# A change to a kernel

A Trainium2 kernel in raw Bass. Each change is traced through the code before it is run; then its result is given, and at the end why.

## The inputs

From the reference program:

~~~python
kernel_name = 'mk_conv_preact_d2_conv_nhwc128_r4_c935c3'
~~~

The reference program's inputs, by name, type and shape:

~~~text
x: float32 [16, 32, 32, 32]
L0_conv_ln_w: float32 [32]
L0_conv_ln_b: float32 [32]
L0_conv_Wq: float32 [32, 128]
L0_conv_Wk: float32 [32, 128]
L0_conv_Wv: float32 [32, 128]
L0_conv_Wg: float32 [32, 128]
L0_conv_bg: float32 [128]
L0_conv_Wo: float32 [128, 32]
L0_conv_bo: float32 [32]
L1_conv_alpha_in: float32 [1]
L1_conv_beta_in: float32 [1]
L1_conv_W_la: float32 [32, 32]
L1_conv_b_la: float32 [32]
L1_conv_W_ga: float32 [32, 32]
L1_conv_b_ga: float32 [32]
L1_conv_W_lb: float32 [32, 32]
L1_conv_b_lb: float32 [32]
L1_conv_W_gb: float32 [32, 32]
L1_conv_b_gb: float32 [32]
L1_conv_alpha_o: float32 [1]
L1_conv_beta_o: float32 [1]
L1_conv_W_go: float32 [32, 32]
L1_conv_b_go: float32 [32]
L1_conv_W_lo: float32 [32, 32]
L1_conv_b_lo: float32 [32]
~~~

## The kernel

This version passes the check below. Parts that the changes do not touch are left out, as marked.

~~~python
import concourse.bass as bass
from concourse import mybir
from contextlib import ExitStack
f32 = mybir.dt.float32
f16 = mybir.dt.float16
bf16 = mybir.dt.bfloat16
ACT = mybir.ActivationFunctionType
ALU = mybir.AluOpType
AX = mybir.AxisListType
N, L, D, H, C = 16, 32, 32, 8, 16
A2, A4 = 4, 8
SB = 4
NS = L // SB
QS = SB * A4
COLS = QS * N
HP = H // 2
EPS = 1e-5
HI, LO = 0, 1
def build(nc, x, ln_w, ln_b, Wq, Wk, Wv, Wg, bg, Wo, bo, al_in, be_in, W_la, b_la, W_ga, b_ga,
          W_lb, b_lb, W_gb, b_gb, al_o, be_o, W_go, b_go, W_lo, b_lo, out):
    ctx = ExitStack()
    with ctx:
        def sb(name, shape, dt=f32):
            return ctx.enter_context(nc.sbuf_tensor(name, shape, dt))
        sem_names = {}
        def sem(name):
            s = ctx.enter_context(nc.semaphore(name))
            sem_names[name] = s
            return s
        x_tok = sb("x_tok", [128, A2, L, D])
        xT = sb("xT", [128, NS * COLS])
        zc = sb("zc", [128, 2, A2, SB, D])
        sq = sb("sq", [128, 1024])
# ... lines 34 to 39 left out
        S_sb = sb("S_sb", [128, QS, A2, N])
# ... lines 41 to 44 left out
        th = sb("th", [128, 2, HP, COLS])
# ... lines 46 to 51 left out
        seqsum = sb("seqsum", [128, 128])
# ... lines 53 to 58 left out
        wqTm = S_sb[:, 0:16].rearrange("p q a n -> p (q a n)").rearrange("p (h m) -> p h m", h=H)
# ... lines 60 to 64 left out
        wo_in = sb("wo_in", [128, HP, D])
        a2mask = sb("a2mask", [128, A2])
        Wo_h = sb("Wo_h", [128, HP, A2, D])
        bg_in = sb("bg_in", [128, HP])
        bg_h = sb("bg_h", [128, HP])
# ... lines 70 to 72 left out
        gn_part = sb("gn_part", [128, 2, D, A2])
        gn_sum = sb("gn_sum", [128, 2, D])
        gn_mv = sb("gn_mv", [128, 2, D])
        gn_tmp = sb("gn_tmp", [128, 3, D])
# ... lines 77 to 85 left out
        st1 = sb("st1", [128, 2, NS, N])
# ... lines 87 to 91 left out
        Wlo_bd = sb("Wlo_bd", [128, A2, D])
        b1_in = sb("b1_in", [128, 2, 2, D])
        b1_r = sb("b1_r", [128, 2, 2, 2, D])
        b1_s = sb("b1_s", [128, 3, 2, 2, D], bf16)
# ... lines 96 to 106 stand in the diff
               for v in (zc[:, :, :, :, :].rearrange("p k a b d -> p (k a b d)"), sq[:, :])]
        a_buf = [u_sb[:, 2 * k:2 * k + 2].rearrange("p h q i -> p (h q i)")
                 .rearrange("p (i c) -> p i c", c=D) for k in (0, 1)]
        b_buf = [u_sb[:, 4 + 2 * k:6 + 2 * k].rearrange("p h q i -> p (h q i)")
                 .rearrange("p (i c) -> p i c", c=D) for k in (0, 1)]
        x_perm = u_sb[:, :, :, :].rearrange("p h q i -> p (h q i)").rearrange("p (b e d) -> p b e d", b=L, e=A2)
        bbd = [PP[:, :, :, :].rearrange("p k q m -> p (k q m)").bitcast(f32)
               .rearrange("p (n j c) -> p n j c", n=4, j=L), x_tok[:, :, :, :]]
        gt = [S_sb[:, 4 * k:4 * k + 4].rearrange("p q a n -> p (q a n)")
              .rearrange("p (a m c) -> p a m c", a=A2, m=2) for k in range(3)]
        x1_nfb = xT[:, :].rearrange("p (b f n) -> p b n f", f=A4, n=N)
        k_sb = og[:, :, :].rearrange("p h c -> p (h c)")
        kT = th[:, :, :, :].rearrange("p k h c -> p (k h c)")
# ... lines 120 to 123 left out
        unit = lambda v, u: half_n(v.rearrange("p (b n f) -> p b n f", n=N, f=A4), u).rearrange("p b n f -> p b (n f)")
        kT_bnf = kT.rearrange("p (f n b) -> p b n f", f=A4, n=N)
        bank_lo = lambda u: PS[(7, 0, 3, 4, 5, 6, 7, 0)[UNITS.index(u)]]
        out_tok = u_sb[:, :, :, :].rearrange("p h q i -> p (h q i)").rearrange("p (a b d) -> p a b d", a=A2, b=L)
        zn_dram = nc.dram_tensor("zn_dram", [N, A4, NS, A2, D * SB * 2], f16, kind="Internal").ap()
        k_dram = nc.dram_tensor("k_dram", [D, A4, A2, N * L], f32, kind="Internal").ap()
        PS = [ctx.enter_context(nc.psum_tensor(f"PS{i}", [128, 512], f32)) for i in range(8)]
# ... lines 131 to 135 left out
        x_in = [sem(f"x_in{i}") for i in range(A2)]
        wts_in = sem("wts_in")
        wts2_in = sem("wts2_in")
        zeros_w = sem("zeros_w")
        zeros_z = sem("zeros_z")
# ... lines 141 to 146 stand in the diff
        wT_mm = sem("wT_mm")
        wprep = sem("wprep")
        wprep_a = sem("wprep_a")
        zeros_w2 = sem("zeros_w2")
# ... lines 151 to 189 left out
        g2_ok = sem("g2_ok")
        g2_mm = sem("g2_mm")
        bbd_z = sem("bbd_z")
        z1_m = [sem("z1_m0"), sem("z1_m1")]
        z1_h = sem("z1_h")
        z1_l = [sem("z1_l0"), sem("z1_l1")]
# ... lines 196 to 206 left out
        k_ok = sem("k_ok")
# ... lines 208 to 224 left out
        def wait_zn(engine, j):
            if isinstance(j, int) and j == 0:
                engine.wait_ge(ln_0, LZ)
            else:
                engine.wait_ge(ln_z, LZ * j)
# ... lines 230 to 254 left out
        def k_store(engine, g):
            engine.wait_ge(k_cp, 2 * g + 2)
# ... lines 257 to 260 left out
        def k_load(engine, g):
            engine.wait_ge(k_st[g % 2], 16 * (g // 2 + 1))
# ... lines 263 to 266 left out
        def _(sp):
            for e in range(A2):
                sp.dma_start(x_tok[:, e].rearrange("p b d -> p (b d)"), x_src[:, e]).then_inc(x_in[e], 16)
# ... lines 270 to 277 left out
            for r in range(2):
                rows = slice(64 * r, 64 * r + 64)
                sp.dma_start(wo_in[rows].rearrange("p k d -> p (k d)"),
                             Wo[r].unsqueeze(0).to_broadcast([A2, C, HP * D])).then_inc(wts_in, 16)
                sp.dma_start(bg_in[rows], bg[r].unsqueeze(0).to_broadcast([A2, C, HP])).then_inc(wts_in, 16)
# ... lines 283 to 290 left out
            for k, b in ((Bgo, b_go), (Blo, b_lo)):
                sp.dma_start(col[:, k:k + 1], b.unsqueeze(0).to_broadcast([A2, D]).unsqueeze(2)).then_inc(wts2_in, 16)
            for k, v in ((Ain, al_in), (Bin, be_in), (Aout, al_o), (Bout, be_o)):
                sp.dma_start(col[:, k:k + 1], v.partition_broadcast(128)).then_inc(wts2_in, 16)
# ... lines 295 to 329 left out
        def pool_ln_front(pool, j, par):
# ... lines 331 to 333 left out
            nc.gpsimd.tensor_tensor(z, x_tok[:, :, bass.ds(j * SB, SB), :],
                                    bcast(bcast(gn_r[:, :], 1, SB), 1, A2), ALU.mult).then_inc(ln_z, 1)
            pool.wait_ge(ln_z, LZ * (j - 1) + 1)
            zf = zc[:, par].rearrange("p e b d -> p (e b) d")
            nc.gpsimd.tensor_tensor(zf, zf, bcast(gn_sh[:, :], 1, A2 * SB), ALU.add).then_inc(ln_z, 1)
        def pool_ln_back(pool, j, par):
# ... lines 340 to 343 left out
            nc.gpsimd.tensor_tensor(zf, zf, bcast(ln_rs[:, par], 2, D), ALU.mult).then_inc(ln_z, 1)
            pool.wait_ge(ln_z, LZ * (j - 1) + 4)
            nc.gpsimd.tensor_tensor(zf, zf, bcast(w_bc[:, :], 1, A2 * SB), ALU.mult).then_inc(ln_z, 1)
            pool.wait_ge(ln_z, LZ * (j - 1) + 5)
            nc.gpsimd.tensor_tensor(zf, zf, bcast(b_bc[:, :], 1, A2 * SB), ALU.add).then_inc(ln_z, 1)
        def pool_ln_low(pool, j, par):
            pool.wait_ge(ln_a, j + 1)
            hl = zn_tok[:, par].rearrange("p e d b k -> p e b d k")
            nc.gpsimd.tensor_tensor(hl[:, :, :, :, LO], zc[:, par], hl[:, :, :, :, HI], ALU.subtract).then_inc(ln_z, 1)
        def pool_norm(pool, m, ks):
            pool.wait_ge(p_rec, 2 * m + ks[0] // 2 + 1)
            for k in ks:
                P = S_sb[:, 8 * k:8 * k + 8].rearrange("p q a n -> p (q a) n")
                nc.gpsimd.tensor_tensor(P, P, bcast(rden[:, 32 * k:32 * k + 32], 2, N), ALU.mult).then_inc(p_nrm, 1)
        def p_low(engine, ops, m, ks):
            for k in ks:
                P = S_sb[:, 8 * k:8 * k + 8].rearrange("p q a n -> p q (a n)")
                engine.wait_ge(p_hi, 4 * m + k + 1)
                ops.tensor_tensor(P2[:, 8 * k:8 * k + 8, LO], P, P2[:, 8 * k:8 * k + 8, HI],
                                  ALU.subtract).then_inc(p_lo, 1)
        def pool_sqx(pool, s):
            pool.wait_ge(x1_ok, s + 1)
            v = xT[:, bass.ds(s * COLS, COLS)]
            nc.gpsimd.tensor_tensor(sqx[:, :], v, v, ALU.mult).then_inc(x1_sq, 1)
        def pool_period(pool, j, par, tail=True, LN=True, stats=True):
            if LN and not (isinstance(j, int) and j == 0):
# ... lines 370 to 378 left out
            own = tail and not (isinstance(j, int) and j == 1)
# ... lines 380 to 385 left out
        def z1_norm(engine, ops, g, done):
            for n in range(4 * g, 4 * g + 4):
                ops.tensor_scalar(z1f[g % 2][:, :, n % 4], xT[:, :].rearrange("p (b f n) -> p f b n", f=A4, n=N)[:, :, :, n],
                                  g2[:, 10, n:n + 1], g2[:, 11, n:n + 1], ALU.mult, ALU.add).then_inc(done, 1)
        def z1_low(engine, ops, g, done):
# ... lines 391 to 397 stand in the diff
            zeros = lambda v: nc.gpsimd.memset(v, 0.0)
            zeros(B1[:, :, :, :, :].rearrange("p k e m d -> p (k e m d)").bitcast(f32))
            zeros(W1_bd[:, :, :, :, :, :].rearrange("p l k e m d -> p (l k e m d)").bitcast(f32))
            zeros(Wgo_bd[:, :, :, :].rearrange("p l e d -> p (l e d)").bitcast(f32))
            zeros(Wlo_bd[:, :, :].rearrange("p e d -> p (e d)"))
            nc.gpsimd.memset(ones_bf[:, :], 1.0)
            nc.gpsimd.memset(ones_col[:, :], 1.0)
            nc.gpsimd.memset(allsum[:, 0], 1.0 / (A2 * N * D))
            nc.gpsimd.memset(allsum[:, 1], 1.0 / (N * L * L * D)).then_inc(zeros_w2, 1)
        @block.gpsimd
        def _(pool):
            nc.gpsimd.memset(minus_half[:, :], -0.5).then_inc(zeros_z, 1)
            seq = seqsum[:, :].rearrange("p (n f) -> p n f", f=A4)
            chn = chsum[:, :].rearrange("p (e c) -> p e c", c=D)
            nc.gpsimd.memset(ident[:, :], 0.0).then_inc(zeros_z, 1)
            nc.gpsimd.memset(seqsum[:, :], 1.0 / (L * L)).then_inc(zeros_z, 1)
# ... lines 414 to 418 left out
            nc.gpsimd.affine_select(out=seq, in_=seq, compare_op=ALU.is_ge, fill=0.0, base=0,
                                    pattern=[[-A4, N], [0, A4]], channel_multiplier=1).then_inc(zeros_z, 1)
# ... lines 421 to 423 left out
            nc.gpsimd.affine_select(out=seq, in_=seq, compare_op=ALU.is_ge, fill=0.0, base=A4 - 1,
                                    pattern=[[A4, N], [0, A4]], channel_multiplier=-1).then_inc(zeros_z, 1)
            nc.gpsimd.affine_select(out=headmask[:, :], in_=headmask[:, :], compare_op=ALU.is_ge, fill=0.0, base=C - 1,
                                    pattern=[[C, H]], channel_multiplier=-1).then_inc(zeros_z, 1)
            for k in range(A2):
                if k:
                    pool.wait_ge(zeros_z, 10 + k)
# ... lines 431 to 443 stand in the diff
                for i in range(2):
                    pool_period(pool, 2 * it + 3 + i, 1 - i)
            for j in range(NS - 1, NS + 2):
                pool_period(pool, j, j % 2, tail=j <= NS, LN=j < NS - 1)
            nc.gpsimd.memset(bbd[1].rearrange("p n j c -> p (n j c)"), 0.0).then_inc(bbd_z, 1)
            pool.wait_ge(u_mm, 8 * NS)
            nc.gpsimd.memset(bbd[0].rearrange("p n j c -> p (n j c)"), 0.0).then_inc(bbd_z, 1)
            pool.wait_ge(g2_ok, 15)
            z1_norm(pool, nc.gpsimd, 1, z1_m[1])
            pool.wait_ge(z1_l[0], 2)
            z1_norm(pool, nc.gpsimd, 2, z1_m[1])
            pool.wait_ge(z1_l[0], 3)
            z1_norm(pool, nc.gpsimd, 3, z1_m[1])
# ... lines 457 to 463 stand in the diff
                v = half_n(x2.rearrange("p (b n f) -> p b n f", n=N, f=A4), u)
                nc.gpsimd.tensor_tensor(v, v, half_n(x1_nfb, u), ALU.add).then_inc(x2_ok[0], 1)
        def act_ln_square(act, j, par):
            act.wait_ge(ln_v, LV * j + 2)
            nc.scalar.activation(sq[:, 0:512], zc[:, par].rearrange("p e b d -> p (e b d)"),
                                 ACT.Square).then_inc(ln_q, 1)
        def act_ln_high(act, j, par, half):
            if isinstance(j, int) and j == 0:
# ... lines 472 to 474 left out
            if not isinstance(j, int) or j >= 2:
                act.wait_ge(zn_st[par], 16 * half)
            nc.scalar.copy(zn_tok[:, par].rearrange("p e d b k -> p e b d k")[:, :, :, :, HI],
                           zc[:, par]).then_inc(ln_a, 1)
        def act_znT(act, j):
            if isinstance(j, int) and j in (1, 2):
                act.wait_ge(zbd_ld, 64 * j)
            act.wait_ge(zT_mm, j + 1)
            src = bank_w[:, :].bitcast(f16).rearrange("p (k n f) -> p k f n", f=A4, n=N)
            dst = znT[:, :, :].rearrange("p k c -> p (k c)").rearrange("p (k f n) -> p k f n", f=A4, n=N)
            nc.scalar.copy(dst, src).then_inc(zT_ok, 1)
        def j_is_late(j):
            return not isinstance(j, int) or j >= 3
        def act_weights(act):
            for g in range(A2):
                rows = slice(D * g, D * g + D)
                nc.scalar.copy(Wv_bd[rows, :, g], wv_in[rows]).then_inc(wprep_a, 1)
            act.wait_ge(wT_mm, 4)
            nc.scalar.mul(w12_f[:, 64:128], PS[6][:, 64:128], 0.5)
            nc.scalar.copy(w12_f[:, 0:64], PS[6][:, 0:64])
            nc.scalar.copy(w12_f[:, 128:192], PS[6][:, 128:192]).then_inc(wprep_a, 1)
        def act_period(act, j, par, half, tail=True, B=True, A=True, LN=True):
            s, m = j - 2, j - 1
            early = isinstance(j, int) and j < 2
            def u_copies(ks):
                for k in ks:
                    act.wait_ge(u_mm, 8 * s + k + 1)
                    nc.scalar.copy(u_sb[:, :, 4 * k:4 * k + 4].rearrange("p h q i -> p q h i"),
                                   bank_u(k)[:, :].rearrange("p (q h i) -> p q h i", q=4, h=H)).then_inc(u_ok, 1)
            def p_high(ks):
                for k in ks:
# ... lines 506 to 508 left out
                    nc.scalar.copy(P2[:, 8 * k:8 * k + 8, HI],
                                   S_sb[:, 8 * k:8 * k + 8].rearrange("p q a n -> p q (a n)")).then_inc(p_hi, 1)
            def t_high(hs):
                for h in hs:
                    act.wait_ge(t_mm, H * j + h + 1)
                    nc.scalar.copy(t_sb[:, HI, :, h], bank_tg(h)[:, :].rearrange("p (q i) -> p q i", i=N)).then_inc(t_hi, 1)
# ... lines 515 to 519 left out
            def gates(ks):
                for k in ks:
                    act.wait_ge(g_mm, HP * j + k + 1)
                    nc.scalar.activation(th[:, par, k], bank_tg(H + k)[:, :], ACT.Tanh, bias=bg_h[:, k:k + 1],
                                         scale=0.5).then_inc(g_th, 1)
# ... lines 525 to 579 left out
                exps((2, 3))
                gates((3,))
        @block.scalar
        def _(act):
            act.wait_ge(zeros_z, 1)
# ... lines 585 to 593 stand in the diff
                nc.scalar.copy(xT[:, COLS * i:COLS * i + COLS].rearrange("p (b f n) -> p b f n", f=A4, n=N),
# ... lines 595 to 601 stand in the diff
            act.wait_ge(wT_mm, 2)
            for g in range(A2):
                rows = slice(D * g, D * g + D)
                nc.scalar.mul(A_bd[rows, HI, :, g], PS[1][rows, 0:256].rearrange("p (h d) -> p h d", h=H),
# ... lines 606 to 611 left out
            for i in range(4, NS):
# ... lines 613 to 617 left out
            for g in range(A2):
                rows = slice(D * g, D * g + D)
                nc.scalar.copy(Wg_bd[rows, HI, :, g], wg_in[rows]).then_inc(wprep_a, 1)
# ... lines 621 to 625 left out
            for j in range(NS - 1, NS + 2):
                act_period(act, j, j % 2, j // 2, tail=j <= NS, A=j < NS, LN=j < NS - 1)
            nc.scalar.activation(scrap[:, 0:1], minus_half[:, 0:1], ACT.Sqrt, scale=-1.0)
            act.wait_ge(x1_ok, NS)
            act.wait_ge(x1_st, 2 * (NS - 1))
            nc.scalar.activation(sqx[:, :], xT[:, (NS - 1) * COLS:], ACT.Square).then_inc(x1_sq, 1)
            act.wait_ge(g2_ok, 12)
# ... lines 633 to 647 stand in the diff
                        z1_high((2, 6, 13).index(A4 * g + f) + 1)
                    i = A4 * g + f
                    act.wait_ge(pj_mm, i + 1)
                    if i >= 3:
                        act.wait_ge(pj_ok, 2 * (i - 2))
                    nc.scalar.activation(gt[i % 3].rearrange("p a m c -> p (a m c)"), PS[i % 3][:, 0:256],
                                         ACT.Tanh, scale=0.5).then_inc(pj_th, 1)
            def k_copies(g):
                if g == 0:
                    act.wait_ge(z1_l[1], 2)
                for h in range(2):
# ... lines 659 to 663 left out
                    nc.scalar.activation(dst.rearrange("p c m -> p (c m)"), PS[3 + i % 4][:, :], ACT.Identity,
                                         accum_out=ksum[:, 0, i:i + 1]).then_inc(k_cp, 1)
                    nc.scalar.activation(sq[:, 512 * h:512 * h + 512], PS[3 + i % 4][:, :], ACT.Square,
# ... lines 667 to 674 left out
            act.wait_ge(g2_ok, 9)
            def out_gates(js):
                for j in js:
                    act.wait_ge(go_mm, j + 1)
                    nc.scalar.activation(tg[:, 512 * j:512 * j + 512], PS[j % 3][:, :], ACT.Tanh,
                                         bias=col[:, BGH:BGH + 1], scale=0.5).then_inc(go_th, 1)
# ... lines 681 to 687 stand in the diff
                                     ACT.Identity, bias=col[:, CV:CV + 1], scale=col[:, KS:KS + 1]).then_inc(lo_s, 1)
            for i in range(0, NS, 2):
                act.wait_ge(x2_mm, i + 1)
                nc.scalar.copy(out_tok[:, :, SB * i:SB * i + SB].rearrange("p e b d -> p b e d"),
                               PS[1 + i % 3][:, :].rearrange("p (b e d) -> p b e d", b=SB, e=A2)).then_inc(x2_cp[0], 1)
        def dve_ln_centre(dve, j, par):
            z = zc[:, par].rearrange("p e b d -> p (e b) d")
            if isinstance(j, int) and j == 0:
# ... lines 696 to 698 left out
            nc.vector.tensor_reduce(ln_mu[:, par], z, op=ALU.add, axis=AX.X).then_inc(ln_v, 1)
            dve.wait_ge(ln_v, LV * j + 1)
            nc.vector.scalar_tensor_tensor(out=z, in0=bcast(ln_mu[:, par], 2, D), scalar=-1.0 / D, in1=z,
                                           op0=ALU.mult, op1=ALU.add).then_inc(ln_v, 1)
        def dve_ln_rstd(dve, j, par):
            dve.wait_ge(ln_q, j + 1)
            nc.vector.tensor_reduce(ln_var[:, par], sq[:, 0:512].rearrange("p (t d) -> p t d", d=D), op=ALU.add,
                                    axis=AX.X).then_inc(ln_v, 1)
            dve.wait_ge(ln_v, LV * j + 3)
            nc.vector.tensor_scalar(ln_ve[:, par], ln_var[:, par], 1.0 / D, EPS, ALU.mult, ALU.add).then_inc(ln_v, 1)
        def dve_sums(dve, m, ks):
            for k in ks:
                dve.wait_ge(s_exp, 4 * m + k + 1)
                nc.vector.tensor_reduce(sums[:, 32 * k:32 * k + 32], S_sb[:, 8 * k:8 * k + 8]
                                        .rearrange("p q a n -> p (q a) n"), op=ALU.add, axis=AX.X).then_inc(p_sum, 1)
        def dve_stats(dve, s):
            dve.wait_ge(x1_ok, s + 1)
            nc.vector.tensor_reduce(st1[:, 0, bass.ds(s, 1)].rearrange("p s n -> p (s n)"),
                                    xT[:, bass.ds(s * COLS, COLS)].rearrange("p (q n) -> p n q", n=N),
                                    op=ALU.add, axis=AX.X).then_inc(x1_st, 1)
            dve.wait_ge(x1_sq, s + 1)
            nc.vector.tensor_reduce(st1[:, 1, bass.ds(s, 1)].rearrange("p s n -> p (s n)"),
                                    sqx[:, :].rearrange("p (q n) -> p n q", n=N),
                                    op=ALU.add, axis=AX.X).then_inc(x1_st, 1)
        def dve_reciprocal(dve, m, half):
            dve.wait_ge(p_sum, 4 * m + 2 * half + 2)
            if not isinstance(m, int) or m >= 1:
                dve.wait_ge(p_nrm, 4 * m)
            nc.vector.reciprocal(rden[:, 64 * half:64 * half + 64], sums[:, 64 * half:64 * half + 64]).then_inc(p_rec, 1)
        def dve_period(dve, j, par, tail=True, B=True, A=True, LN=True, stats=True):
# ... lines 729 to 748 left out
            def gate_o(ks):
                for k in ks:
                    dve.wait_ge(o_mm, HP * s + k + 1)
                    dve.wait_ge(g_th, HP * s + k + 1)
                    nc.vector.scalar_tensor_tensor(out=og[:, k], in0=th[:, par, k], scalar=1.0, in1=bank_b(k)[:, :],
                                                   op0=ALU.add, op1=ALU.mult).then_inc(o_ok, 1)
            for h in range(H if A else 0):
# ... lines 756 to 758 left out
                nc.vector.tensor_tensor(t_sb[:, LO, :, h], bank_tg(h)[:, :].rearrange("p (q i) -> p q i", i=N),
                                        t_sb[:, HI, :, h], ALU.subtract).then_inc(t_lo, 1)
# ... lines 761 to 767 left out
            for k in range(4 if A else 0):
                S = bank_s(k)[:, :].rearrange("p (r n) -> p r n", n=N)
                dve.wait_ge(s_mm, 4 * j + k + 1)
                nc.vector.tensor_reduce(nmax[:, k % 2], S, op=ALU.max, axis=AX.X).then_inc(s_max, 1)
# ... lines 772 to 774 left out
                nc.vector.tensor_tensor(S_sb[:, 8 * k:8 * k + 8].rearrange("p q a n -> p (q a) n"), S,
                                        bcast(nmax[:, k % 2], 2, N), ALU.subtract).then_inc(s_sub, 1)
# ... lines 777 to 780 left out
            if B:
                dve.wait_ge(w_mm, s + 1)
                v = xT[:, bass.ds(s * COLS, COLS)]
                nc.vector.scalar_tensor_tensor(out=v, in0=bank_w[:, :], scalar=bo_col[:, 0:1], in1=v,
                                               op0=ALU.add, op1=ALU.add).then_inc(x1_ok, 1)
        WP1 = 3 + 3 + 4 + 4
        WPREP2 = 16 + 12 + 1 + 5 + 3
        def dve_weights2(dve):
            dve.wait_ge(zeros_w2, 1)
            dve.wait_ge(wprep_a, 14)
            for g in range(A2):
                rows = slice(D * g, D * g + D)
                for kind in range(2):
                    nc.vector.tensor_copy(W1_bd[rows, HI, kind, g].rearrange("p m d -> p (m d)"),
                                          w12_f[rows, 64 * kind:64 * kind + 64]).then_inc(wprep2, 1)
                nc.vector.tensor_copy(Wgo_bd[rows, HI, g], w12_f[rows, 128:160]).then_inc(wprep2, 1)
                nc.vector.tensor_copy(Wlo_bd[rows, g], w12_f[rows, 160:192]).then_inc(wprep2, 1)
            dve.wait_ge(wprep2, 16)
            for g in range(A2):
                rows = slice(D * g, D * g + D)
                for kind in range(2):
                    nc.vector.tensor_tensor(W1_bd[rows, LO, kind, g].rearrange("p m d -> p (m d)"),
                                            w12_f[rows, 64 * kind:64 * kind + 64],
                                            W1_bd[rows, HI, kind, g].rearrange("p m d -> p (m d)"),
                                            ALU.subtract).then_inc(wprep2, 1)
                nc.vector.tensor_tensor(Wgo_bd[rows, LO, g], w12_f[rows, 128:160], Wgo_bd[rows, HI, g],
                                        ALU.subtract).then_inc(wprep2, 1)
        def dve_biases2(dve):
            dve.wait_ge(wts2_in, WTS2)
            nc.vector.tensor_scalar(b1_in[:, 1], b1_in[:, 1], 0.5, None, ALU.mult).then_inc(wprep2, 1)
            n = 16 + 12 + 1
            rest = b1_in[:, :, :, :]
            for r in range(3):
# ... lines 814 to 817 left out
                if r < 2:
                    nc.vector.tensor_tensor(b1_r[:, r], rest, b1_s[:, r], ALU.subtract).then_inc(wprep2, 1)
                    n += 1
                    rest = b1_r[:, r]
            for r in range(3):
                row = slice(32 * r, 32 * r + 1)
# ... lines 824 to 827 left out
            return nc.vector.memset(v, 0.0)
        @block.vector
        def _(dve):
            zero(A_bd[:, :, :, :, :].rearrange("p k h e d -> p (k h e d)").bitcast(f32))
# ... lines 832 to 847 stand in the diff
            dve.wait_ge(wprep, 1)
            dve.wait_ge(zeros_z, NZ_MASKS)
            nc.vector.tensor_tensor(wqTm, bcast(wqT[:, :, :].rearrange("p e d -> p (e d)"), 1, H),
# ... lines 851 to 862 stand in the diff
                                           op0=ALU.mult, op1=ALU.mult).then_inc(gn_ok, 1)
            zf = zc[:, 0].rearrange("p e b d -> p (e b) d")
# ... lines 865 to 871 stand in the diff
            for g in range(A2):
                rows = slice(D * g, D * g + D)
                nc.vector.scalar_tensor_tensor(out=A_bd[rows, LO, :, g], in0=PS[1][rows, 0:256]
                                               .rearrange("p (h d) -> p h d", h=H), scalar=0.25,
                                               in1=A_bd[rows, HI, :, g], op0=ALU.mult,
                                               op1=ALU.subtract).then_inc(wprep, 1)
# ... lines 878 to 881 left out
            for n, by in ((4, bcast(ln_rs[:, 0], 2, D)), (5, bcast(w_bc[:, :], 1, A2 * SB))):
                nc.vector.tensor_tensor(zf, zf, by, ALU.mult).then_inc(ln_0, 1)
                dve.wait_ge(ln_0, n)
            nc.vector.tensor_tensor(zf, zf, bcast(b_bc[:, :], 1, A2 * SB), ALU.add).then_inc(ln_0, 1)
# ... lines 886 to 888 left out
            nc.vector.tensor_tensor(hl[:, :, :, :, LO], zc[:, 0], hl[:, :, :, :, HI], ALU.subtract).then_inc(ln_0, 1)
            nc.vector.tensor_tensor(a2mask[:, :], headmask[:, 0:A2], headmask[:, A2:H], ALU.add).then_inc(wprep, 1)
            dve.wait_ge(wprep, 8)
            nc.vector.tensor_scalar(a2mask[:, :], a2mask[:, :], 0.5, None, ALU.mult).then_inc(wprep, 1)
            dve.wait_ge(wts_in, WTS)
            dve.wait_ge(wprep, 9)
            nc.vector.tensor_tensor(Wo_h[:, :, :, :], bcast(wo_in[:, :, :], 2, A2),
                                    bcast(bcast(a2mask[:, :], 2, D), 1, HP), ALU.mult).then_inc(wprep, 1)
            dve_ln_rstd(dve, 1, 1)
            dve.wait_ge(wprep_a, 9)
            for g in range(A2):
                rows = slice(D * g, D * g + D)
                nc.vector.tensor_tensor(Wg_bd[rows, LO, :, g], wg_in[rows], Wg_bd[rows, HI, :, g],
                                        ALU.subtract).then_inc(wprep, 1)
# ... lines 903 to 907 left out
            for j in range(NS - 1, NS + 2):
                dve_period(dve, j, j % 2, tail=j <= NS, A=j < NS, LN=j < NS - 1)
            dve_stats(dve, NS - 1)
            def step(n, ins):
                ins.then_inc(g2_ok, 1)
                dve.wait_ge(g2_ok, n)
            dve.wait_ge(x1_st, 2 * NS)
            step(1, nc.vector.tensor_reduce(g2[:, 0:2], st1[:, :, :, :].rearrange("p k s n -> p k n s"),
                                            op=ALU.add, axis=AX.X))
            dve.wait_ge(g2_mm, 1)
            step(2, nc.vector.tensor_copy(g2[:, 2:4].rearrange("p k n -> p (k n)"), PS[0][:, 0:2 * N]))
            step(3, nc.vector.tensor_tensor(g2[:, 4], g2[:, 2], g2[:, 2], ALU.mult))
            step(4, nc.vector.tensor_tensor(g2[:, 8], g2[:, 3], g2[:, 4], ALU.subtract))
            step(5, nc.vector.tensor_scalar(g2[:, 5], g2[:, 8], EPS, None, ALU.add))
            step(6, nc.vector.reciprocal(g2[:, 7], g2[:, 5]))
            step(7, nc.vector.tensor_tensor(g2[:, 9], g2[:, 8], g2[:, 7], ALU.mult))
            step(8, nc.vector.tensor_reduce(col[:, V:V + 1], g2[:, 9], op=ALU.add, axis=AX.X))
            nc.vector.tensor_scalar(col[:, BGH:BGH + 1], col[:, Bgo:Bgo + 1], 0.5, None, ALU.mult).then_inc(g2_ok, 1)
            dve.wait_ge(g2_mm, 2)
            step(10, nc.vector.tensor_scalar(col[:, RV:RV + 1], PS[1][:, 0:1], EPS, None, ALU.add))
            step(11, nc.vector.reciprocal(col[:, T0:T0 + 1], col[:, RV:RV + 1]))
            step(12, nc.vector.tensor_scalar(g2[:, 5], g2[:, 7], col[:, T0:T0 + 1], None, ALU.mult))
            dve.wait_ge(rsq, 2)
            step(13, nc.vector.tensor_scalar(g2[:, 10], g2[:, 6], col[:, Ain:Ain + 1], None, ALU.mult))
            step(14, nc.vector.scalar_tensor_tensor(out=g2[:, 4], in0=g2[:, 2], scalar=-1.0, in1=g2[:, 10],
                                                    op0=ALU.mult, op1=ALU.mult))
            step(15, nc.vector.tensor_scalar(g2[:, 11], g2[:, 4], col[:, Bin:Bin + 1], None, ALU.add))
            z1_norm(dve, nc.vector, 0, z1_m[0])
# ... lines 936 to 941 stand in the diff
                    dve.wait_ge(k_mm, 2 * (g - 1))
                    dve.wait_ge(bbd_ld[g % 2], 64 * (g // 2))
                dve.wait_ge(pj_th, i + 1)
                lin = PS[i % 3][:, 256:512].rearrange("p (a m c) -> p a m c", a=A2, m=2)
                for m, dst in ((0, a_buf), (1, b_buf)):
                    nc.vector.scalar_tensor_tensor(out=dst[g % 2][:, A2 * f:A2 * f + A2], in0=gt[i % 3][:, :, m],
                                                   scalar=1.0, in1=lin[:, :, m], op0=ALU.add,
                                                   op1=ALU.mult).then_inc(pj_ok, 1)
                if i == 2:
                    z1_low(dve, nc.vector, 1, z1_l[0])
            def kstep(n, ins):
                ins.then_inc(k_ok, 1)
                dve.wait_ge(k_ok, n)
            dve.wait_ge(k_cp, 8)
            dve.wait_ge(k_sq, 8)
# ... lines 957 to 974 stand in the diff
                nc.vector.scalar_tensor_tensor(out=unit(x2, u), in0=unit(tg, u), scalar=1.0, in1=unit(x2, u),
                                               op0=ALU.add, op1=ALU.mult).then_inc(lo_g, 1)
                if u not in POOL_UNITS:
                    dve.wait_ge(lo_g, i + 1)
                    v = half_n(x2.rearrange("p (b n f) -> p b n f", n=N, f=A4), u)
                    nc.vector.tensor_tensor(v, v, half_n(x1_nfb, u), ALU.add).then_inc(x2_ok[1], 1)
            for i in range(1, NS, 2):
# ... lines 982 to 985 left out
        def mm(o, l, r, start=True, stop=True):
            return nc.tensor.matmul(o, l, r, start=start, stop=stop)
        def split_mm(o, wt, mv):
            mm(o, wt[HI], mv[HI], True, False)
            mm(o, wt[LO], mv[HI], False, False)
            return mm(o, wt[HI], mv[LO], False, True)
        def pe_znT(pe, j, par):
            wait_zn(pe, j)
            if not isinstance(j, int) or j >= 3:
# ... lines 995 to 997 left out
            for k in (HI, LO):
# ... lines 999 to 1002 left out
        def pe_t(pe, j, hs=range(H)):
            if hs[0] == 0:
                pe.wait_ge(zT_ok, j + 1)
            for h in hs:
                if h >= 3:
                    pe.wait_ge(t_lo, H * j + h - 2)
                elif not isinstance(j, int) or j >= 1:
                    pe.wait_ge(g_th, HP * (j - 1) + h + 2)
                split_mm(bank_tg(h)[:, :], [A_bd[:, k, h].rearrange("p e d -> p (e d)") for k in (HI, LO)],
                         [znT[:, k] for k in (HI, LO)]).then_inc(t_mm, 1)
        def pe_gate(pe, j, ks):
            for k in ks:
                if k < 3:
                    pe.wait_ge(t_lo, H * j + H - 2 + k)
                else:
                    pe.wait_ge(g_th, HP * j + 1)
                split_mm(bank_tg(H + k)[:, :],
                         [Wg_bd[:, p, 2 * k:2 * k + 2].rearrange("p h e c -> p (h e c)") for p in (HI, LO)],
                         [znT[:, p] for p in (HI, LO)]).then_inc(g_mm, 1)
# ... lines 1022 to 1035 left out
        def pe_PT(pe, s, ks):
            for k in ks:
                pe.wait_ge(p_lo, 4 * s + k + 1)
                if k >= 2:
                    pe.wait_ge(pt_ok[k % 2], 2 * s + 1)
                for q in range(8 * k, 8 * k + 8):
                    last = nc.tensor.transpose(bank_b(k)[:, :].bitcast(f16)[:, 128 * (q % 8):128 * (q % 8) + 128],
                                               P2[:, q].rearrange("p k m -> p (k m)"), ident16[:, :])
                last.then_inc(pt_mm, 1)
        def pe_u(pe, s, par, half):
            pe.wait_ge(Z_ld[par], 128 * (half + 1))
            for k in range(8):
# ... lines 1048 to 1051 left out
                for q in range(4 * k, 4 * k + 4):
                    b, f = divmod(q, A4)
                    o = bank_u(k)[:, 128 * (q % 4):128 * (q % 4) + 128]
                    Zq = Z[:, par, f].rearrange("p e d b k -> p (e d) b k")[:, :, b]
                    mm(o, Zq[:, :, HI], PT[:, q], True, False)
                    last = mm(o, Zq[:, :, LO], PT[:, q], False, True)
                last.then_inc(u_mm, 1)
        def pe_o(pe, s, ks):
            if ks[0] == 0:
                pe.wait_ge(u_ok, 8 * (s + 1))
            for k in ks:
                if k >= 2:
                    pe.wait_ge(o_ok, HP * s + k - 1)
                for r in range(2):
                    last = mm(bank_b(k)[64 * r:64 * r + 64], Wv_bd[:, 2 * k + r].rearrange("p e c -> p (e c)"),
                              u_sb[:, 2 * k + r].rearrange("p q i -> p (q i)"))
                last.then_inc(o_mm, 1)
        def pe_out(pe, s, ks):
            for k in ks:
                pe.wait_ge(o_ok, HP * s + k + 1)
                last = mm(bank_w[:, :], Wo_h[:, k].rearrange("p e d -> p (e d)"), og[:, k], k == 0, k == HP - 1)
            if ks[-1] == HP - 1:
                last.then_inc(w_mm, 1)
        def pe_period(pe, j, par, half, B=True, A=True):
            s = j - 2
            if not B:
# ... lines 1078 to 1083 left out
                pe_scores(pe, j, (2,))
                pe_gate(pe, j, (3,))
                if j == 0:
                    pe_znT(pe, 1, 1)
                pe_scores(pe, j, (3,))
# ... lines 1089 to 1095 stand in the diff
                pe_PT(pe, s, (2, 3))
# ... lines 1097 to 1103 stand in the diff
            pe_t(pe, j, range(3, H))
            pe_o(pe, s, (2, 3))
            pe_scores(pe, j, (0, 1))
            pe_gate(pe, j, (0, 1))
            pe_out(pe, s, (0,))
            pe_scores(pe, j, (2,))
            pe_gate(pe, j, (2,))
            pe_out(pe, s, (1, 2))
            pe_scores(pe, j, (3,))
            pe_out(pe, s, (3,))
            pe_gate(pe, j, (3,))
        @block.tensor
        def _(pe):
            pe.wait_ge(wts_in, WTS)
            pe.wait_ge(zeros_z, NZ_MASKS)
# ... lines 1119 to 1124 stand in the diff
                    pe.wait_ge(xT_ok, i - 1)
# ... lines 1126 to 1135 stand in the diff
                        last = mm(PS[1][:, D * h:D * h + D], wqTm[:, h], wkT[:, :])
                    last.then_inc(wT_mm, 1)
            pe.wait_ge(xT_ok, NS)
            pe_znT(pe, 0, 0)
# ... lines 1140 to 1150 left out
            for j in range(NS - 1, NS + 2):
                pe_period(pe, j, j % 2, j // 2 - 1, A=j < NS)
            pe.wait_ge(wprep2, WPREP2)
            pe.wait_ge(g2_ok, 1)
            mm(PS[0][:, 0:2 * N], chsum[:, :], g2[:, 0:2].rearrange("p k n -> p (k n)")).then_inc(g2_mm, 1)
            pe.wait_ge(g2_ok, 8)
            mm(PS[1][:, 0:1], allsum[:, 0], col[:, V:V + 1]).then_inc(g2_mm, 1)
            mm(PS[2][:, 0:1], Wlo_bd[:, :, :].rearrange("p e d -> p (e d)"), ones_col[:, :]).then_inc(g2_mm, 1)
            pe.wait_ge(g2_ok, 10)
            def project(g):
                for f in range(A4):
                    i = A4 * g + f
                    if f == 0 or i == A4 // 2:
                        pe.wait_ge(z1_l[g // 2], (1 + f // 4, 3, 1, 2)[g])
                    if i == 2:
                        pe.wait_ge(g2_ok, 16)
# ... lines 1167 to 1169 left out
                    zz = [z1[p][:, f, 4 * g:4 * g + 4].rearrange("p n b -> p (n b)") for p in (HI, LO)]
                    W = [W1_bd[:, p].rearrange("p k e m d -> p (k e m d)") for p in (HI, LO)]
                    mm(o, ones_bf[:, :], B1[:, :, :, :, :].rearrange("p k e m d -> p (k e m d)"), True, False)
                    mm(o, zz[HI], W[HI], False, False)
                    mm(o, zz[LO], W[HI], False, False)
                    mm(o, zz[HI], W[LO], False, True).then_inc(pj_mm, 1)
# ... lines 1176 to 1205 left out
            pe.wait_ge(k_ok, 1)
            mm(PS[7][:, 0:2], allsum[:, 1], ksum2[:, :]).then_inc(ks_mm, 1)
            out_gates((7,))
            def lo(u):
                mm(bank_lo(u)[:, :], Wlo_bd[:, :, :].rearrange("p e d -> p (e d)"), half_n(kT_bnf, u)).then_inc(lo_mm, 1)
            for u, engine_sem, n in ((0, k_ok, 2),
# ... lines 1212 to 1249 left out
~~~

## The check

Each version is built for the chip and then run in the instruction-level simulator with its race detector on. The run must end, and the outputs must be finite and agree with the reference within bounds. A version can fail by a data race, a semaphore race, a deadlock, NaN or inf, wrong values, a read of memory that it has not written, or a refusal by the build. The simulator fills memory that was never written with NaN and refuses most reads of bytes that still belong to an earlier tile.

## Change 1, to the kernel above

~~~diff
--- before.py
+++ after.py
@@ -96,11 +96,13 @@
         B1 = sb("B1", [128, 2, A2, 2, D], bf16)
         ones_bf = sb("ones_bf", [128, 128], bf16)
         ones_col = sb("ones_col", [128, 1])
-        col = sb("col", [128, 16])
+        col = sb("col", [128, 18])
         g2 = sb("g2", [128, 12, N])
         ksum = sb("ksum", [128, 2, 8])
         ksum2 = sb("ksum2", [128, 2])
-        (Bgo, Blo, Ain, Bin, Aout, Bout, V, RV, SC, KR, KS, KT, CV, T0, BGH, RW) = range(16)
+        (Bgo, Blo, Ain, Bin, Aout, Bout, V, RV, SC, KR, KS, KT, CV, T0, BGH, RW, BOH, BLH) = range(18)
+        gn_sq = th[:, :, :, :].rearrange("p k h c -> p (k h c)").rearrange("p (e m) -> p e m", e=A2)
+        gn_x = S_sb[:, 0:16].rearrange("p q a n -> p (q a n)")
         z1 = [t_sb[:, k].rearrange("p q h i -> p (q h i)").rearrange("p (a n b) -> p a n b", a=A4, n=N)
               for k in (HI, LO)]
         z1f = [v.rearrange("p (f n b) -> p f n b", f=A4, n=4)
@@ -141,6 +143,7 @@
         sq_ok = sem("sq_ok")
         sqred = sem("sqred")
         gn_ok = sem("gn_ok")
+        x_sum = sem("x_sum")
         rsq = sem("rsq")
         rsq_k = sem("rsq_k")
         gn_mm = sem("gn_mm")
@@ -391,7 +394,7 @@
             halves = 2 if g == 0 else 1
             for k in range(halves):
                 fs = slice(A4 // halves * k, A4 // halves * (k + 1))
-                engine.wait_ge(z1_h, g + k + 1 + (g > 0))
+                engine.wait_ge(z1_h, 4 + g)
                 ops.tensor_tensor(z1[LO][:, fs, 4 * g:4 * g + 4], z1f[g % 2][:, fs], z1[HI][:, fs, 4 * g:4 * g + 4],
                                   ALU.subtract).then_inc(done, 1)
         def pool_clear2():
@@ -431,13 +434,20 @@
                 nc.gpsimd.affine_select(out=chn, in_=chn, compare_op=ALU.not_equal, fill=1.0 / (L * L), base=-D * k,
                                         pattern=[[0, A2], [-1, D]], channel_multiplier=1).then_inc(zeros_z, 1)
             nc.gpsimd.tensor_copy(ident16[:, :], ident[:, :]).then_inc(zeros_z, 1)
+            chunk = lambda e: x_tok[:, e].rearrange("p b d -> p (b d)")
+            pool.wait_ge(x_in[1], 16)
+            pool.wait_ge(x_in[2], 16)
+            nc.gpsimd.tensor_tensor(gn_x, chunk(1), chunk(2), ALU.add).then_inc(x_sum, 1)
+            pool.wait_ge(x_in[3], 16)
+            pool.wait_ge(x_sum, 1)
+            nc.gpsimd.tensor_tensor(gn_x, gn_x, chunk(3), ALU.add).then_inc(x_sum, 1)
             nc.gpsimd.memset(zbd[:, :, :, :].rearrange("p e k c -> p (e k c)").bitcast(f32), 0.0).then_inc(zeros_z, 1)
             for k in range(2):
                 nc.gpsimd.memset(Z[:, k].rearrange("p f e d b k -> p (f e d b k)").bitcast(f32), 0.0).then_inc(zeros_z, 1)
-            pool_clear2()
-            pool.wait_ge(gn_ok, 10)
+            pool.wait_ge(gn_ok, 9)
             pool.wait_ge(wts_in, WTS)
             pool_ln_front(pool, 1, 1)
+            pool_clear2()
             for j in range(3):
                 pool_period(pool, j, j % 2, tail=j >= 1, stats=False)
             with pool.Fori(0, LOOPS) as it:
@@ -457,7 +467,7 @@
             z1_low(pool, nc.gpsimd, 2, z1_l[1])
             z1_low(pool, nc.gpsimd, 3, z1_l[1])
             k_load(pool, 2)
-            pool.wait_ge(k_ok, 5)
+            pool.wait_ge(k_ok, 4)
             nc.gpsimd.tensor_tensor(col[:, KR:KR + 1], col[:, RV:RV + 1], minus_half[:, 0:1], ALU.pow).then_inc(rsq_k, 1)
             for u in POOL_UNITS:
                 pool.wait_ge(lo_g, UNITS.index(u) + 1)
@@ -585,9 +595,8 @@
             nc.scalar.activation(scrap[:, 0:1], minus_half[:, 0:1], ACT.Sqrt, scale=-1.0)
             for e in range(A2):
                 act.wait_ge(x_in[e], 16)
-                if e >= 1:
-                    act.wait_ge(sqred, e)
-                nc.scalar.activation(sq[:, :], x_tok[:, e].rearrange("p b d -> p (b d)"), ACT.Square).then_inc(sq_ok, 1)
+                nc.scalar.activation(gn_sq[:, e], x_tok[:, e].rearrange("p b d -> p (b d)"), ACT.Square).then_inc(sq_ok, 1)
+            for e in range(A2):
                 nc.scalar.copy(x_perm[:, :, e], x_tok[:, e]).then_inc(xp_ok, 1)
             def xT_copy(i):
                 act.wait_ge(xT_mm, i + 1)
@@ -595,7 +604,7 @@
                                PS[2 + i % 2][:, :].rearrange("p (b n f) -> p b f n", f=A4, n=N)).then_inc(xT_ok, 1)
             for i in range(2):
                 xT_copy(i)
-            act.wait_ge(gn_ok, 9)
+            act.wait_ge(gn_ok, 8)
             nc.scalar.activation(gn_r[:, :], gn_tmp[:, 2], ACT.Sqrt).then_inc(rsq, 1)
             for i in range(2, 4):
                 xT_copy(i)
@@ -633,15 +642,12 @@
             nc.scalar.activation(g2[:, 6], g2[:, 5], ACT.Sqrt).then_inc(rsq, 1)
             nc.scalar.activation(scrap[:, 0:1], minus_half[:, 0:1], ACT.Tanh)
             def z1_high(g):
-                if g == 0:
-                    act.wait_ge(z1_m[0], 4)
-                else:
-                    act.wait_ge(z1_m[1], 4 * g)
-                halves = 2 if g == 0 else 1
-                for k in range(halves):
-                    fs = slice(A4 // halves * k, A4 // halves * (k + 1))
-                    nc.scalar.copy(z1[HI][:, fs, 4 * g:4 * g + 4], z1f[g % 2][:, fs]).then_inc(z1_h, 1)
-            z1_high(0)
+                act.wait_ge(z1_m[1], 4 * g)
+                nc.scalar.copy(z1[HI][:, :, 4 * g:4 * g + 4], z1f[g % 2]).then_inc(z1_h, 1)
+            act.wait_ge(g2_ok, 15)
+            for n in range(4):
+                nc.scalar.activation(z1[HI][:, :, n], xT[:, :].rearrange("p (b f n) -> p f b n", f=A4, n=N)[:, :, :, n],
+                                     ACT.Identity, scale=g2[:, 10, n:n + 1], bias=g2[:, 11, n:n + 1]).then_inc(z1_h, 1)
             def gates(g):
                 for f in range(A4):
                     if A4 * g + f in (2, 6, 13):
@@ -681,7 +687,7 @@
             out_gates(range(0, 6))
             k_copies(3)
             out_gates((6, 7))
-            act.wait_ge(k_ok, 12)
+            act.wait_ge(k_ok, 8)
             for u in UNITS:
                 act.wait_ge(lo_mm, UNITS.index(u) + 1)
                 nc.scalar.activation(unit(x2, u), bank_lo(u)[:, :].rearrange("p (b m) -> p b m", m=32),
@@ -832,16 +838,19 @@
             zero(Wg_bd[:, :, :, :, :].rearrange("p k h e c -> p (k h e c)").bitcast(f32))
             zero(Wv_bd[:, :, :, :].rearrange("p h e c -> p (h e c)"))
             zero(b1_in[:, :, :, :].rearrange("p k m d -> p (k m d)")).then_inc(zeros_w, 1)
+            def gn_reduce(out, v):
+                return nc.vector.tensor_reduce(out, v.rearrange("p (b d) -> p d b", d=D), op=ALU.add, axis=AX.X)
+            dve.wait_ge(x_in[0], 16)
+            gn_reduce(gn_part[:, 0, :, 0], x_tok[:, 0].rearrange("p b d -> p (b d)")).then_inc(gn_ok, 1)
             for e in range(A2):
-                dve.wait_ge(x_in[e], 16)
-                nc.vector.tensor_reduce(gn_part[:, 0, :, e], x_tok[:, e].rearrange("p b d -> p d b"), op=ALU.add,
-                                        axis=AX.X).then_inc(gn_ok, 1)
                 dve.wait_ge(sq_ok, e + 1)
-                nc.vector.tensor_reduce(gn_part[:, 1, :, e], sq[:, :].rearrange("p (b d) -> p d b", d=D), op=ALU.add,
-                                        axis=AX.X).then_inc(sqred, 1)
-            dve.wait_ge(gn_ok, 4)
+                gn_reduce(gn_part[:, 1, :, e], gn_sq[:, e]).then_inc(sqred, 1)
             dve.wait_ge(sqred, 4)
-            nc.vector.tensor_reduce(gn_sum[:, :, :], gn_part[:, :, :, :], op=ALU.add, axis=AX.X).then_inc(gn_ok, 1)
+            nc.vector.tensor_reduce(gn_sum[:, 1], gn_part[:, 1], op=ALU.add, axis=AX.X).then_inc(gn_ok, 1)
+            dve.wait_ge(x_sum, 2)
+            gn_reduce(gn_part[:, 0, :, 1], gn_x).then_inc(gn_ok, 1)
+            dve.wait_ge(gn_ok, 3)
+            nc.vector.tensor_tensor(gn_sum[:, 0], gn_part[:, 0, :, 0], gn_part[:, 0, :, 1], ALU.add).then_inc(gn_ok, 1)
             dve.wait_ge(wT_mm, 1)
             nc.vector.tensor_copy(wqT[:, :, :], bcast(PS[4][:, 0:D], 1, A2)).then_inc(wprep, 1)
             nc.vector.tensor_copy(wkT[:, :], PS[4][:, D:2 * D]).then_inc(wprep, 1)
@@ -851,12 +860,12 @@
                                     bcast(headmask[:, :], 2, 128), ALU.mult).then_inc(wprep, 1)
             dve.wait_ge(gn_mm, 1)
             nc.vector.tensor_copy(gn_mv[:, :, :].rearrange("p k d -> p (k d)"), PS[0][:, 0:2 * D]).then_inc(gn_ok, 1)
+            dve.wait_ge(gn_ok, 5)
+            nc.vector.tensor_tensor(gn_tmp[:, 0], gn_mv[:, 0], gn_mv[:, 0], ALU.mult).then_inc(gn_ok, 1)
             dve.wait_ge(gn_ok, 6)
-            nc.vector.tensor_tensor(gn_tmp[:, 0], gn_mv[:, 0], gn_mv[:, 0], ALU.mult).then_inc(gn_ok, 1)
-            dve.wait_ge(gn_ok, 7)
             nc.vector.scalar_tensor_tensor(out=gn_tmp[:, 1], in0=gn_mv[:, 1], scalar=EPS, in1=gn_tmp[:, 0],
                                            op0=ALU.add, op1=ALU.subtract).then_inc(gn_ok, 1)
-            dve.wait_ge(gn_ok, 8)
+            dve.wait_ge(gn_ok, 7)
             nc.vector.reciprocal(gn_tmp[:, 2], gn_tmp[:, 1]).then_inc(gn_ok, 1)
             dve.wait_ge(rsq, 1)
             nc.vector.scalar_tensor_tensor(out=gn_sh[:, :], in0=gn_mv[:, 0], scalar=-1.0, in1=gn_r[:, :],
@@ -865,7 +874,7 @@
             nc.vector.tensor_tensor(zc[:, 0], x_tok[:, :, 0:SB, :], bcast(bcast(gn_r[:, :], 1, SB), 1, A2),
                                     ALU.mult).then_inc(ln_0, 1)
             dve.wait_ge(ln_0, 1)
-            dve.wait_ge(gn_ok, 10)
+            dve.wait_ge(gn_ok, 9)
             nc.vector.tensor_tensor(zf, zf, bcast(gn_sh[:, :], 1, A2 * SB), ALU.add).then_inc(ln_0, 1)
             dve_ln_centre(dve, 0, 0)
             dve.wait_ge(wprep_a, 4)
@@ -936,6 +945,8 @@
             z1_low(dve, nc.vector, 0, z1_l[0])
             dve.wait_ge(g2_mm, 3)
             nc.vector.tensor_copy(col[:, RW:RW + 1], PS[2][:, 0:1]).then_inc(g2_ok, 1)
+            nc.vector.tensor_scalar(col[:, BOH:BOH + 1], col[:, Bout:Bout + 1], 0.5, None, ALU.mult).then_inc(g2_ok, 1)
+            nc.vector.tensor_scalar(col[:, BLH:BLH + 1], col[:, Blo:Blo + 1], 0.5, None, ALU.mult).then_inc(g2_ok, 1)
             for i in range(4 * A4):
                 g, f = divmod(i, A4)
                 if f == 0 and g >= 2:
@@ -957,18 +968,18 @@
             kstep(1, nc.vector.tensor_reduce(ksum2[:, :], ksum[:, :, :], op=ALU.add, axis=AX.X))
             dve.wait_ge(ks_mm, 1)
             kstep(2, nc.vector.tensor_copy(g2[:, 0, 0:2], PS[7][:, 0:2]))
-            kstep(3, nc.vector.tensor_tensor(col[:, T0:T0 + 1], g2[:, 0, 0:1], g2[:, 0, 0:1], ALU.mult))
-            kstep(4, nc.vector.tensor_tensor(col[:, V:V + 1], g2[:, 0, 1:2], col[:, T0:T0 + 1], ALU.subtract))
-            kstep(5, nc.vector.tensor_scalar(col[:, RV:RV + 1], col[:, V:V + 1], EPS, None, ALU.add))
+            kstep(3, nc.vector.scalar_tensor_tensor(out=col[:, V:V + 1], in0=g2[:, 0, 0:1], scalar=g2[:, 0, 0:1],
+                                                    in1=g2[:, 0, 1:2], op0=ALU.mult, op1=ALU.subtract))
+            kstep(4, nc.vector.tensor_scalar(col[:, RV:RV + 1], col[:, V:V + 1], -1.0, EPS, ALU.mult, ALU.add))
+            kstep(5, nc.vector.tensor_scalar(col[:, T0:T0 + 1], g2[:, 0, 0:1], -1.0, None, ALU.mult))
             dve.wait_ge(rsq_k, 1)
-            kstep(6, nc.vector.tensor_tensor(col[:, SC:SC + 1], col[:, KR:KR + 1], col[:, Aout:Aout + 1], ALU.mult))
-            kstep(7, nc.vector.scalar_tensor_tensor(out=col[:, T0:T0 + 1], in0=g2[:, 0, 0:1], scalar=-1.0,
-                                                    in1=col[:, SC:SC + 1], op0=ALU.mult, op1=ALU.mult))
-            kstep(8, nc.vector.tensor_tensor(col[:, KT:KT + 1], col[:, T0:T0 + 1], col[:, Bout:Bout + 1], ALU.add))
-            kstep(9, nc.vector.tensor_tensor(col[:, V:V + 1], col[:, KT:KT + 1], col[:, RW:RW + 1], ALU.mult))
-            kstep(10, nc.vector.tensor_tensor(col[:, T0:T0 + 1], col[:, V:V + 1], col[:, Blo:Blo + 1], ALU.add))
-            kstep(11, nc.vector.tensor_scalar(col[:, CV:CV + 1], col[:, T0:T0 + 1], 0.5, None, ALU.mult))
-            kstep(12, nc.vector.tensor_scalar(col[:, KS:KS + 1], col[:, SC:SC + 1], 0.5, None, ALU.mult))
+            kstep(6, nc.vector.tensor_scalar(col[:, KS:KS + 1], col[:, KR:KR + 1], col[:, Aout:Aout + 1], 0.5,
+                                             ALU.mult, ALU.mult))
+            dve.wait_ge(g2_ok, 18)
+            kstep(7, nc.vector.tensor_scalar(col[:, KT:KT + 1], col[:, KS:KS + 1], col[:, T0:T0 + 1],
+                                             col[:, BOH:BOH + 1], ALU.mult, ALU.add))
+            kstep(8, nc.vector.tensor_scalar(col[:, CV:CV + 1], col[:, KT:KT + 1], col[:, RW:RW + 1],
+                                             col[:, BLH:BLH + 1], ALU.mult, ALU.add))
             dve.wait_ge(go_th, 8)
             for i, u in enumerate(UNITS):
                 dve.wait_ge(lo_s, i + 1)
@@ -1089,7 +1100,8 @@
                 if j == 1:
                     pe_znT(pe, 2, 0)
                 return
-            pe_PT(pe, s, (0, 1))
+            if not isinstance(j, int) or j <= NS:
+                pe_PT(pe, s, (0, 1))
             if A and j_is_late(j):
                 pe_znT(pe, j, par)
             if B:
@@ -1097,7 +1109,12 @@
                 pe_u(pe, s, par, half)
             if not A:
                 pe_o(pe, s, range(HP))
-                pe_out(pe, s, range(HP))
+                pe_out(pe, s, (0, 1, 2))
+                if j == NS:
+                    pe_PT(pe, s + 1, (0,))
+                pe_out(pe, s, (3,))
+                if j == NS:
+                    pe_PT(pe, s + 1, (1,))
                 return
             pe_t(pe, j, (0, 1, 2))
             pe_o(pe, s, (0, 1))
@@ -1119,6 +1136,8 @@
             for k in range(2):
                 last = nc.tensor.transpose(PS[4][:, D * k:D * k + D], wq_in[:, k], ident[0:D, 0:D])
             last.then_inc(wT_mm, 1)
+            pe.wait_ge(gn_ok, 4)
+            mm(PS[0][:, 0:2 * D], seqsum[:, :], gn_sum[:, :, :].rearrange("p k d -> p (k d)")).then_inc(gn_mm, 1)
             pe.wait_ge(xp_ok, A2)
             for i in range(NS):
                 if i >= 2:
@@ -1126,10 +1145,6 @@
                 for b in range(SB):
                     last = nc.tensor.transpose(PS[2 + i % 2][:, 128 * b:128 * b + 128], x_perm[:, SB * i + b].rearrange("p e d -> p (e d)"), ident[:, :])
                 last.then_inc(xT_mm, 1)
-                if i == 1:
-                    pe.wait_ge(gn_ok, 5)
-                    mm(PS[0][:, 0:2 * D], seqsum[:, :], gn_sum[:, :, :].rearrange("p k d -> p (k d)")
-                       ).then_inc(gn_mm, 1)
                 if i == 2:
                     pe.wait_ge(wprep, 3)
                     for h in range(H):
~~~

### Trace

1. The diff in order.
- `col` grows to 18, with BOH and BLH; `gn_sq` aliases `th`, `gn_x` aliases `S_sb[:, 0:16]`.
- New semaphore `x_sum`.
- `z1_low` waits `z1_h >= 4 + g`.
- Pool adds chunks 1 to 3 into `gn_x`, waits `gn_ok` 9 instead of 10, and runs `pool_clear2` after `pool_ln_front(1, 1)`; its later `k_ok` wait is 4 instead of 5.
- ACT writes squares to `gn_sq[:, e]`, drops the `sqred` wait, and waits `gn_ok` 8.
- `z1_high(0)` is replaced by four Identity activations gated on `g2_ok` 15.
- ACT waits `k_ok` 8 instead of 12.
- DVE group-norm statistics are rewritten and `gn_ok` is renumbered.
- DVE adds BOH and BLH; the k chain shrinks to 8 steps.
- PE moves two `pe_PT` calls into period NS, and the `gn_mm` matmul (bank PS[0]) before the transposes.

2. Shapes of the aliases. `th` holds 2*4*512 = 4096 floats, which is 4 x 1024, matching a chunk of 32*32 per e. `S_sb[:, 0:16]` holds 16*4*16 = 1024, one chunk. `col` grows by 8 bytes, so no space question arises.

3. Is `gn_x` overwritten early by `wqTm`, the same bytes? Pool writes it (`x_sum` 1, then 2, with `pool.wait_ge(x_sum, 1)` between the two adds). DVE reads after `dve.wait_ge(x_sum, 2)`, and waits `gn_ok` 3 before going on; the third increment is that very reduce. `wqTm` is written by DVE further down, so that closes it. `x_in[1..3]` are waited on at 16 each before their chunks.

4. Is `gn_sq` overwritten by the gates in `th`? DVE waits `sqred` 4 before `gn_ok` can reach 2, and ACT waits `gn_ok` 8 before any period. All four reads are therefore finished. Each square is read after `sq_ok >= e + 1`, in separate slots, so dropping the old `sqred` wait exposes no reuse.

5. `gn_ok` count: first x reduce 1, `gn_sum[:, 1]` 2, `gn_x` reduce 3, `gn_sum[:, 0]` 4, `gn_mv` 5, `gn_tmp[:, 0]` 6, `gn_tmp[:, 1]` 7, reciprocal 8, `gn_sh` 9. PE waits 4, DVE waits 5, 6 and 7, ACT waits 8, and Pool and DVE wait 9. All agree. Can PE's early wait on 4 hang? DVE reaches 4 from `x_in`, `sq_ok` and `x_sum` alone, and none of these needs the later transposes. No cycle there.

6. `pool_clear2` after the front: its consumer `dve_weights2` waits `zeros_w2` 1, and DVE has produced `gn_ok` 9 before it. The call site of `dve_weights2` and the first lines of `pool_ln_front` are left out. Nothing printed forms a cycle.

7. `z1_h` count. The four activations give 1 to 4, and `z1_high(1)` to `z1_high(3)` give 5, 6 and 7. `z1_low` waits 4, 5, 6, 7 for g = 0 to 3, which is consistent. ACT's operands `g2[:, 10]` and `g2[:, 11]` come from steps 13 and 15, covered by `act.wait_ge(g2_ok, 15)`. HI is correctly formed without `z1f`.

8. Who now orders `z1f[0]`? The subtraction for g = 0 still reads `z1f[0][:, fs]`. Its writer is `z1_norm(dve, nc.vector, 0, z1_m[0])`, four `tensor_scalar` instructions on n = 0 to 3 that raise `z1_m[0]` from 1 to 4. The next DVE line is `z1_low(dve, nc.vector, 0, z1_l[0])`. Inside it the only wait is `engine.wait_ge(z1_h, 4 + g)`, which is `z1_h >= 4`.

9. Does `z1_h >= 4` imply `z1_m[0] = 4`? In the old version ACT did `act.wait_ge(z1_m[0], 4)` before the HI copies, so `z1_h` carried the DVE writes. That wait was removed with `z1_high(0)`. The new activations wait `g2_ok` 15 and read `xT` and `g2` only. Their four increments hang off step 15, before `z1_norm` begins, and ACT and DVE then run side by side. No printed wait on `z1_m[0]` remains.

10. Does being on one DVE queue order the pair? The Trainium skill's VectorE page says that the drain does not make a same-engine read-after-write safe without a semaphore, and the Bass notes say same-engine waits are often required. The kernel itself follows this everywhere nearby: `step` waits on its own increment, and `kstep` does too. Here n = 3's write of `z1f[0][:, :, 3]` is directly followed by the read of `z1f[0][:, 0:4]`, which covers that column. Only the foreign wait `z1_h` stands between. The write and read overlap in `zc` with nothing ordering them.

11. Groups 1 to 3 of the same path. `z1_high(g)` waits `z1_m[1] >= 4 * g`, and `z1_norm` for g = 1, 2, 3 raises it to 4, 8, 12 on Pool. Then `z1_h` 5, 6, 7 carries those writes to the lows. These close; only g = 0 lost its edge.

12. The k chain. V = mean^2 - E, RV = -V + EPS, so the variance sign is right. KS = KR*Aout*0.5, KT = KS*(-mean) + Bout/2, CV = KT*RW + Blo/2. Algebra is the same as the old 12 steps. RW, BOH and BLH raise `g2_ok` to 16, 17, 18, and DVE waits 18. Pool's `k_ok` 4 follows RV, and ACT's 8 follows CV. The waits hold.

13. `pe_PT(pe, s + 1, (0,))` at j = NS runs after `pe_out` for k = 2 (`o_ok` HP*s + 3), and the call for (1,) after `o_ok` HP*s + 4. So the DVE reads in `gate_o` of those banks are finished. The period j = NS + 1 skips the pair by `j <= NS`. The consumer's lines are left out.

14. Weighing. The arithmetic, the renumbering and the aliases hold on the printed lines. One fault is found: the lost edge from `z1_m[0]` to the g = 0 low subtraction. It is independent of timing, since a detector that tracks semaphore order finds no path from the DVE writes of `z1f[0]` to the DVE read. Values may come out right in an in-order simulator, so the first report expected is a data race on `zc`.

Verdict before the run: it fails with a data race (chance of passing: 9 in 100).

### Result

The version failed with a data race.

~~~text
RaceCondition: Single-core race (core 0)
READ(zc) without proper synchronization with prior op WRITE(zc) which is DVE instruction #375, but this READ is only synchronized with DVE instructions through #374.
Prior Instruction I-2245 : DVE TensorScalarPtr wait:S[g2_ok]>=15 out=[dt.float32@zc_set:[[1024, 128], [128, 8], [1, 32]]] in=[dt.float32@xT_set:[[4096, 128], [16, 8], [128, 32]], dt.float32@g2_set+160:[[192, 128], [1, 1]], dt.float32@g2_set+176:[[192, 128], [1, 1]]] op0=AluOpType.mult reverse0=False op1=AluOpType.add reverse1=False apply_transpose=False is_tensor_scalar_addr=False is_scalar_tensor_tensor=False is_tensor_tensor_scan=False negate_second_output=False  update:S[z1_m0]++1
Current Instruction I-2250 : DVE TensorTensor wait:S[z1_h]>=4 out=[dt.float16@t_sb_set+4096:[[8192, 128], [512, 4], [1, 128]]] in=[dt.float32@zc_set:[[1024, 128], [1, 512]], dt.float16@t_sb_set:[[8192, 128], [512, 4], [1, 128]]] op=AluOpType.subtract  update:S[z1_l0]++1
~~~

## Trying a fix

Steps 8 to 10 found this. I-2245 is the last `z1_norm` write of `z1f[0]` in `zc`, raising `z1_m0`; I-2250 is the `z1_low` read, waiting only `z1_h` >= 4. DVE must wait `z1_m[0]` 4; groups 1 to 3 keep their edges.

~~~diff
--- before.py
+++ after.py
@@ -943,4 +943,5 @@
             step(15, nc.vector.tensor_scalar(g2[:, 11], g2[:, 4], col[:, Bin:Bin + 1], None, ALU.add))
             z1_norm(dve, nc.vector, 0, z1_m[0])
+            dve.wait_ge(z1_m[0], 4)
             z1_low(dve, nc.vector, 0, z1_l[0])
             dve.wait_ge(g2_mm, 3)
~~~

Only the four `tensor_scalar` instructions of group 0 raise `z1_m[0]`, so a count of 4 covers every column that both halves of `z1_low` read. They stand ahead of the wait on the same queue and need nothing behind it, so no deadlock arises. The remaining risk is a fault that this stop hid, in `project`, the shortened k chain or left-out lines; the printed counts there agree. Chance of passing: 88 in 100.

The patched version passed the check.

The run confirms that one added wait passes; the patched version was not run on a chip. The patch cures the fault and gives up nothing of the change: ACT still bypasses `z1f[0]` for g = 0. The same wait inside `z1_low` for `g == 0` would serve too. The try's cause calls I-2245 "the last `z1_norm` write"; its `g2_set+160` is column n = 0, so it is the first. The remaining hunks passed only together.

## Why change 1 failed

The message shows the deciding rule: DVE queue order alone does not synchronize a read after a write. Before the change, `act.wait_ge(z1_m[0], 4)` in `z1_high(0)` made `z1_h` carry the four DVE writes back to DVE.

Chip harm is not settled (not run). The Trainium skill's VectorE page measured stale reads at the tail of the directly preceding write, and found that one intervening DVE op removes them. Three lie between the named pair; n = 3's write precedes this read directly. Its last elements are at f = 7, or at f = 3 and f = 7 together if it runs in the 2×_2P mode that the same page allows an fp32 `tensor_scalar` between SBUF operands, and the read takes f 0 to 3.

The trace in hindsight. Steps 8 to 10 decided it, and they hold. Recounting gives the trace's figures: `gn_ok` 1 to 9, `z1_h` 4 to 7, `k_ok` 8. Step 10 singled out n = 3's write; the message names n = 0, and all four were equally unordered for the checker. Step 14's "may come out right" was a guess, and the result does not settle it. Step 6 rested on left-out lines of `pool_ln_front` and the `dve_weights2` call, step 13 on the left-out consumer and `bank_b`. The patched version keeps both changes, so the check accepts them there.

To carry over. When an engine's work is rewritten to bypass a buffer and its wait on that buffer's writer goes, check every remaining reader of the buffer that took its order from that wait, the writer's own engine included.
